# Adapter attention, cluster-gated feed-forward and state-space mixer block

A Trainium2 kernel in Tile, and a series of changes to it. Each change is traced through the code, then its result is given.

The kernel keeps `x`, eight tiles of 128 tokens by 512 channels, in SBUF and updates it in place through attention with an adapter, a feed-forward step and a state-space mixer. Projections split each fp32 operand into two `F32R` parts, and `mm3` accumulates three products in PSUM, which the scalar and vector engines then read out. In the mixer, `cum` holds running sums of `da` within chunks of 128 tokens; `differences` turns them into decay exponents from `cumd` in DRAM, read along the free axis, and `col_t` in SBUF, one value per partition. Each of the 64 channel blocks is weighted, multiplied on the tensor engine and gated, and all but the last are spilled to DRAM for the output projection. Tracked reads and writes of tiles place the semaphores, and the `bufs` of each tag bound how many tiles are live.

## The inputs

The reference program's inputs, by name, type and shape:

~~~text
L0_attn_a_x: float32 [4, 256, 512]
L0_attn_a_w_attn: float32 [1536, 512]
L0_attn_a_w_proj: float32 [512, 512]
L0_attn_a_adapter_wte: float32 [10, 512]
L0_attn_a_gating: float32 [1]
L0_attn_b_in_proj_w: float32 [18560, 512]
L0_attn_b_conv_w: float32 [10240, 1, 4]
L0_attn_b_conv_b: float32 [10240]
L0_attn_b_dt_bias: float32 [128]
L0_attn_b_A_log: float32 [128]
L0_attn_b_D: float32 [128]
L0_attn_b_norm_w: float32 [8192]
L0_attn_b_out_w: float32 [512, 8192]
L0_ffn_weight: float32 [512, 512]
L0_ffn_bias: float32 [512]
L0_ffn_centroids: float32 [64, 512]
L0_ffn_assignments: int32 [512]
~~~

## The kernel

This version passes the check below. Parts that the changes do not touch are left out, as marked.

~~~python
from contextlib import ExitStack
import numpy as np
import concourse.bass as bass
import concourse.tile as tile
from concourse import mybir
from concourse._compat import with_exitstack
F32 = mybir.dt.float32
F32R = mybir.dt.float32r
BF16 = mybir.dt.bfloat16
I32 = mybir.dt.int32
U32 = mybir.dt.uint32
AF = mybir.ActivationFunctionType
ALU = mybir.AluOpType
AX = mybir.AxisListType
PSUM = bass.MemoryType.PSUM
DRAM = bass.MemoryType.DRAM
P = 128
B, L, C = 4, 256, 512
NT = B * L
TT = NT // P
KC = C // P
NH, HD = 32, 16
NA = 10
H, PD, N, G = 128, 64, 128, 8
INTER = H * PD
NB = INTER // P
GB = NB // G
NCL = 64
FH = (NCL + C) // 2
EPS = 1e-5
COLS = {}
# ... lines 32 to 37 left out
NCOL = _at
NCOL_KEEP = COLS["ident"][1]
NCOL_ATTN = COLS["bdv"][1]
def constants():
    c = np.zeros((P, NCOL), np.float32)
    def put(name, v):
        c[: v.shape[0], COLS[name][0] : COLS[name][1]] = v
# ... lines 45 to 69 left out
):
    nc = tc.nc
    load = nc.sync.dma_start
    keep = ctx.enter_context(tc.tile_pool(name="keep", bufs=1))
    dram = ctx.enter_context(tc.tile_pool(name="dram", bufs=1, space=DRAM))
    x = keep.tile([P, TT, C], F32, name="x")
    con = keep.tile([P, NCOL_KEEP], F32, name="con")
    ident = con[:, : COLS["ident"][1]]
    eps = keep.tile([P, 1], F32, name="eps")
    nc.vector.memset(eps, EPS)
    ones = keep.tile([P, P], F32, name="ones")
    nc.vector.memset(ones, 1.0)
    stat = ctx.enter_context(tc.tile_pool(name="stat", bufs=4))
    def split(hl, v):
        nc.scalar.copy(hl[0], v)
        nc.vector.tensor_tensor(hl[1], v, hl[0].bitcast(F32), ALU.subtract)
    def mm3(o, ls, rs, first=True, last=True):
        n = len(ls)
        for k in range(n):
            (lh, ll), (rh, rl) = ls[k], rs[k]
            nc.tensor.matmul(o, lh, rh, start=(first and k == 0), stop=False)
            nc.tensor.matmul(o, lh, rl, start=False, stop=False)
            nc.tensor.matmul(o, ll, rh, start=False, stop=(last and k == n - 1))
    class Norm:
        def __init__(self, name):
            self.mv = keep.tile([P, TT, 2], F32, name=f"{name}mv")
            self.rstd = keep.tile([P, TT], F32, name=f"{name}rs")
        def stats(self, t):
            st = stat.tile([P, 6], F32, name="st", tag="st")
            nc.vector.bn_stats(st, x[:, t, :])
            nc.vector.bn_aggr(self.mv[:, t, :], st)
        def root(self, a, b):
            r = self.rstd[:, a:b]
            nc.scalar.activation(r, self.mv[:, a:b, 1], AF.Sqrt, bias=eps)
            nc.vector.reciprocal(r, r)
        def turned(self, t, xn, tr, xs):
            nc.vector.tensor_scalar(
                xn, x[:, t, :], self.mv[:, t, 0:1], self.rstd[:, t : t + 1],
                ALU.subtract, ALU.mult,
            )
            for k in range(KC):
                nc.tensor.transpose(tr[:, k, :], xn[:, k * P : (k + 1) * P], ident)
            split(xs, tr)
    class Feed:
        def __init__(self, name, w1, p2):
            self.norm = Norm(name)
            self.name, self.p2 = name, p2
            t = lambda n, s, d=F32: w1.tile(s, d, name=f"{name}{n}")
            self.bias = t("b", [P, C])
            load(self.bias, ffb.to_broadcast([P, C]))
            idx = t("i", [NCL, 1])
            load(idx, cst[:NCL, COLS["idx"][0] : COLS["idx"][1]])
            asg_i = t("a", [NCL, C], I32)
            load(asg_i, asg.to_broadcast([NCL, C]))
            self.onehot = t("o", [NCL, C], BF16)
            nc.vector.tensor_scalar(self.onehot, asg_i, idx, None, ALU.is_equal)
            self.w = [t(f"w{j}", [P, KC, 2, FH], F32R) for j in range(2)]
            for k in range(KC):
                r = p2.tile([P, 2, FH], F32, name=f"{name}r", tag="fr")
                load(r, ffw[:, k])
                split([v[:, k] for v in self.w], r)
            self.new = t("x", [P, TT, C])
            self.hits = t("h", [P, NCL])
            nc.gpsimd.memset(self.hits, 0.0)
        def tile(self, t, xs, halves):
            p2 = self.p2
            pa, pb = halves
            for j, o in enumerate(halves):
                mm3(o, [[v[:, k, :] for v in xs] for k in range(KC)],
                    [[v[:, k, j, :] for v in self.w] for k in range(KC)])
            small = lambda n, w: p2.tile([P, w], F32, name=f"{self.name}{n}", tag=f"f{n}")
            nm = small("nm", 1)
            nc.vector.tensor_reduce(nm, pa[:, :NCL], AX.X, ALU.max, negate=True)
            nc.vector.tensor_scalar(nm, nm, 10.0, None, ALU.mult)
            e, se = small("e", NCL), small("se", 1)
            nc.scalar.activation(e, pa[:, :NCL], AF.Exp, bias=nm, scale=10.0, accum_out=se)
            nc.vector.reciprocal(se, se)
            hit, sel = small("hit", NCL), small("sel", 1)
            nc.vector.tensor_scalar(hit, e, se, 0.01, ALU.mult, ALU.is_gt)
            nc.vector.tensor_reduce(sel, hit, AX.X, ALU.max)
            nc.vector.tensor_tensor(self.hits, self.hits, hit, ALU.max)
            new = self.new[:, t, :]
            m = FH - NCL
            nc.vector.tensor_tensor(new[:, :m], pa[:, NCL:], self.bias[:, :m], ALU.add)
            nc.vector.tensor_tensor(new[:, m:], pb, self.bias[:, m:], ALU.add)
            nc.vector.scalar_tensor_tensor(new, new, sel, x[:, t, :], ALU.mult, ALU.add)
        def select(self, cnt, rows):
            nc.tensor.matmul(cnt, self.hits, ones, start=True, stop=True)
            csel = self.p2.tile([NCL, P], BF16, name=f"{self.name}c", tag="fc")
            nc.vector.tensor_scalar(csel, cnt, 0.5, None, ALU.is_gt)
            nc.tensor.matmul(rows, csel, self.onehot, start=True, stop=True)
            self.mask = rows.bitcast(U32)
        def take(self, t):
            nc.vector.copy_predicated(x[:, t, :], self.mask, self.new[:, t, :])
    def attention(later):
        with ExitStack() as es:
            inner = ExitStack()
            pool = lambda name, bufs, **kw: es.enter_context(tc.tile_pool(name=name, bufs=bufs, **kw))
            w1 = pool("a_w", 1)
            p1 = pool("a1", 1)
            p2 = pool("a2", 2)
            p3 = pool("a3", 3)
            ps = pool("a_m", 2, space=PSUM)
            ps_s = pool("a_s", 3, space=PSUM)
            ps_t = pool("a_t", 2, space=PSUM)
            ps_y = pool("a_y", 1, space=PSUM)
            acon = w1.tile([P, NCOL_ATTN - NCOL_KEEP], F32, name="acon")
            col = lambda name: acon[:, COLS[name][0] - NCOL_KEEP : COLS[name][1] - NCOL_KEEP]
            rot = col("rot").rearrange("p (c f s d) -> p c f s d", c=2, f=2, s=2)
            identb = w1.tile([P, P], BF16, name="identb")
            negb = w1.tile([P, P], BF16, name="negb")
            gate_s = w1.tile([P, 1], F32, name="gate_s")
            wp_s = [w1.tile([P, KC, C], F32R, name=f"wp{j}") for j in range(2)]
            norm = Norm("a")
            def weights(w, src, tag):
                for k in range(0, KC, 2):
                    r = p2.tile([P, 2, C], F32, name="ar", tag=tag)
                    load(r, src[:, k : k + 2, :])
                    for j in range(2):
                        split([v[:, k + j, :] for v in w], r[:, j, :])
            def normed(norm, t):
                xn = p1.tile([P, C], F32, name="axn", tag="axn")
                tr = ps.tile([P, KC, P], F32, name="tr", tag="m")
                xs = [p2.tile([P, KC, P], F32R, name=f"axs{j}", tag=f"axs{j}") for j in range(2)]
                norm.turned(t, xn, tr, xs)
                return xs
            def projected(xs, w):
                pq = ps.tile([P, C], F32, name="pq", tag="m")
                mm3(pq, [[v[:, k, :] for v in xs] for k in range(KC)],
                    [[v[:, k, :] for v in w] for k in range(KC)])
                return pq
            def rotated(pq, c, f, name):
# ... lines 202 to 205 left out
                t1 = p2.tile([P, NH, HD], F32, name="t1", tag="t1")
                nc.vector.tensor_tensor(t1, pv, cos, ALU.mult)
                t2 = p1.tile([P, NH, HD], F32, name="t2", tag="t2")
# ... lines 209 to 211 left out
                r = p2.tile([P, NH, HD], F32, name=name, tag=name)
                nc.gpsimd.tensor_tensor(r, t1, t2, ALU.add)
                return r
            NS = 3
            stacks = [[w1.tile([P, 8, 4, HD], F32R, name=f"st{f}{i}") for i in range(NS)] for f in range(2)]
            for f in range(2):
                for v in stacks[f]:
                    nc.gpsimd.memset(v.bitcast(F32), 0.0)
            turn_at = [0, 0]
            HI = (slice(0, 2), slice(0, 3, 2))
            LO = (2, 1)
            def stacked(src, f, n=P):
                st = stacks[f][turn_at[f] % NS]
                turn_at[f] += 1
                v = src.unsqueeze(2)
                nc.scalar.copy(st[:n, :, HI[f], :], v.to_broadcast([n, 8, 2, HD]))
                nc.gpsimd.tensor_tensor(
                    st[:n, :, LO[f], :], src, st[:n, :, 0, :].bitcast(F32), ALU.subtract
                )
                return st.rearrange("p h s d -> p (h s d)").bitcast(F32)
            wte_s = p1.tile([P, KC, 80], F32, name="wte_s", tag="t2")
            wt = [p1.tile([P, KC, 80], F32R, name=f"wt{j}") for j in range(2)]
            akbd = w1.tile([P, 4, 4, 2 * NA], F32R, name="akbd")
            def adapter_weights():
                pk = ps.tile([80, C], F32, name="pk", tag="m")
                mm3(pk, [[v[:, k, :] for v in wt] for k in range(KC)],
                    [[v[:, k, :] for v in wk_s] for k in range(KC)])
                ak = p2.tile([80, NH, HD], F32, name="ak", tag="t1")
                bdk = col("bdk")[:20].unsqueeze(1).unsqueeze(3).to_broadcast([20, NH // 2, 2, HD])
                nc.vector.tensor_tensor(
                    ak[:20].rearrange("p (b e) d -> p b e d", e=2),
                    pk[:20].rearrange("p (b e d) -> p b e d", e=2, d=HD), bdk, ALU.mult,
                )
                for q in range(4):
                    s = stacked(ak[:20, q * 8 : q * 8 + 8, :], 1, 20)
                    tr = ps.tile([P, 4, 2 * NA], F32, name="tra", tag="m")
                    for j in range(4):
                        nc.tensor.transpose(tr[:, j, :], s[:20, j * P : (j + 1) * P], ident[:20, :20])
                    nc.scalar.copy(akbd[:, q], tr)
            avbd = w1.tile([80, 4, P], F32, name="avbd")
            def adapter_values():
                pv = ps.tile([80, C], F32, name="pv", tag="m")
                mm3(pv, [[v[:, k, :] for v in wt] for k in range(KC)],
                    [[v[:, k, :] for v in wv_s] for k in range(KC)])
                nc.vector.tensor_tensor(
                    avbd,
                    pv.rearrange("p (s c) -> p s c", s=4),
                    col("bdv")[:80].unsqueeze(1).to_broadcast([80, 4, P]),
                    ALU.mult,
                )
            vs = [w1.tile([P, 2, C + HD], F32, name=f"av{i}") for i in range(2)]
# ... lines 263 to 265 left out
            def prepared(b):
                xs = []
                for c in range(2):
                    xs.append(normed(norm, 2 * b + c))
                    yield
                    for f, w in ((0, wq_s), (1, wk_s)):
                        qk[b, c, f] = rotated(projected(xs[c], w), c, f, f"r{f}{c}")
                        yield
                for c in range(2):
                    nc.scalar.copy(vs[b % 2][:, c, :C], projected(xs[c], wv_s))
                    yield
            def pieces(b, q):
                out = []
                for f in range(2):
                    o = p2.tile([P, 4, L], F32R, name=f"pc{f}", tag=f"pc{f}")
                    for c in range(2):
                        s = stacked(qk[b, c, f][:, q * 8 : q * 8 + 8, :], f)
                        tr = ps.tile([P, 4, P], F32, name="trp", tag="m")
# ... lines 284 to 289 left out
            def adapter_scores(b, q):
                pa = ps.tile([P, 2, 8, NA], F32, name="pa", tag="m")
                for c in range(2):
                    for j in range(4):
                        nc.tensor.matmul(
                            pa[:, c, 2 * j : 2 * j + 2, :].rearrange("p h a -> p (h a)"),
                            turned_[b, q][0][:, j, c * P : (c + 1) * P], akbd[:, q, j, :], start=True, stop=True,
                        )
                nc.scalar.copy(state[b]["as"][:, :, q * 8 : q * 8 + 8, :], pa)
            state = {}
            def begin(b):
                state[b] = {
                    "as": p2.tile([P, 2, NH, NA], F32, name="as"),
                    "rs": p2.tile([P, 2, NH], F32, name="rs"),
                    "y": p1.tile([P, 2, C], F32, name="y"),
                    "ya": p1.tile([P, 2, C], F32, name="ya"),
                    "yT": [p1.tile([P, KC, L], F32R, name=f"yT{j}") for j in range(2)],
                }
            def scores(b, u):
                qT, kT = turned_[b, u // 2]
                rs = state[b]["rs"]
                es_ = [p2.tile([P, 4, (c + 1) * P], F32, name=f"e{c}", tag=f"e{c}") for c in range(2)]
                for c in range(2):
                    n = (c + 1) * P
                    for pr in range(2):
                        rows = slice(64 * pr, 64 * pr + 64)
                        sc = ps_s.tile([P, 2, L], F32, name="sc", tag="sc")
                        for j in range(2):
                            blk = (u % 2) * 2 + j
                            nc.tensor.matmul(
                                sc[:, j, :], qT[rows, blk, c * P : (c + 1) * P], kT[rows, blk, :],
                                start=True, stop=False,
                            )
                            nc.tensor.matmul(
                                sc[:, j, n - P : n], identb, negb, start=False, stop=True
                            )
                        nm = p3.tile([P, 2], F32, name="nmx", tag="nmx")
                        nc.vector.tensor_reduce(nm, sc[:, :, :n], AX.X, ALU.max, negate=True)
                        for j in range(2):
                            h = 4 * u + 2 * j + pr
                            nc.scalar.activation(
                                es_[c][:, 2 * j + pr, :], sc[:, j, :n], AF.Exp,
                                bias=nm[:, j : j + 1], accum_out=rs[:, c, h : h + 1],
                            )
                return es_
            def turn(es_):
                e0, e1 = (
                    p2.tile([P, 4, (2 - c) * P], F32, name=f"eT{c}", tag=f"eT{c}") for c in range(2)
                )
                for src, k, dst in (
                    (es_[0], 0, e0[:, :, :P]), (es_[1], 0, e0[:, :, P:]), (es_[1], 1, e1)
                ):
                    pt = ps_t.tile([P, 4, P], F32, name="ptr", tag="pt")
                    for j in range(4):
                        nc.tensor.transpose(pt[:, j, :], src[:, j, k * P : (k + 1) * P], ident)
                    nc.vector.tensor_copy(dst, pt)
                return e0, e1
            def weigh(b, u, eT):
                v = vs[b % 2]
                py = ps_y.tile([P, L], F32, name="py", tag="py")
# ... lines 350 to 361 left out
                ys = p2.tile([P, L], F32, name="ys")
                nc.scalar.copy(ys, py)
                return ys
            def gathered(b, u, ys):
                tr = ps.tile([P, 2, 4, 32], F32, name="try", tag="m")
                for c in range(2):
                    nc.tensor.transpose(
                        tr[:, c].rearrange("p h d -> p (h d)"), ys[:, c * P : (c + 1) * P], ident
                    )
                st = state[b]
                ry = p2.tile([P, 2, 4], F32, name="ry")
                nc.vector.reciprocal(ry, st["rs"][:, :, 4 * u : 4 * u + 4])
                nc.vector.tensor_tensor(
                    st["y"][:, :, 64 * u : 64 * u + 64].rearrange("p c (h d) -> p c h d", h=4),
                    tr[:, :, :, :HD], ry.unsqueeze(3).to_broadcast([P, 2, 4, HD]), ALU.mult,
                )
            def adapted(b):
                st = state[b]
                sc = st["as"].rearrange("p c h a -> p (c h) a")
                wide = lambda v: v.unsqueeze(2).to_broadcast([P, 2 * NH, NA])
                nm = p1.tile([P, 2 * NH], F32, name="anm")
                nc.vector.tensor_reduce(nm, sc, AX.X, ALU.max, negate=True)
                nc.gpsimd.tensor_tensor(sc, sc, wide(nm), ALU.add)
                nc.scalar.activation(sc, sc, AF.Exp, scale=float(4.0 / np.sqrt(np.float32(C))))
                sa = p1.tile([P, 2 * NH], F32, name="asum")
                nc.vector.tensor_reduce(sa, sc, AX.X, ALU.add)
                nc.vector.reciprocal(sa, sa)
                nc.vector.tensor_scalar(sa, sa, gate_s, None, ALU.mult)
                nc.gpsimd.tensor_tensor(sc, sc, wide(sa), ALU.mult)
                yield
                for c in range(2):
                    pt = ps.tile([80, 4, P], F32, name="pt", tag="m")
                    for s in range(4):
                        h = c * NH + s * 8
                        nc.tensor.transpose(
                            pt[:, s, :], sc[:, h : h + 8, :].rearrange("p h a -> p (h a)"), ident
                        )
                    paT = p1.tile([80, 4, P], F32, name="paT")
                    nc.scalar.copy(paT, pt)
                    pa = ps.tile([P, C], F32, name="pya", tag="m")
                    for s in range(4):
                        nc.tensor.matmul(
                            pa[:, s * P : (s + 1) * P], paT[:, s, :], avbd[:, s, :],
                            start=True, stop=True,
                        )
                    nc.scalar.copy(st["ya"][:, c, :], pa)
                    yield
            def closed(b, k):
                st = state[b]
                y = st["y"][:, :, k * P : (k + 1) * P]
                nc.vector.tensor_tensor(y, y, st["ya"][:, :, k * P : (k + 1) * P], ALU.add)
                tr = ps.tile([P, L], F32, name="try2", tag="m")
                for c in range(2):
                    nc.tensor.transpose(tr[:, c * P : (c + 1) * P], y[:, c, :], ident)
                split([v[:, k, :] for v in st["yT"]], tr)
            def ended(b):
                st = state.pop(b)
                for c in range(2):
                    po = ps.tile([P, C], F32, name="po", tag="m")
                    cs = slice(c * P, (c + 1) * P)
                    mm3(po, [[v[:, k, cs] for v in st["yT"]] for k in range(KC)],
                        [[v[:, k, :] for v in wp_s] for k in range(KC)])
                    t = 2 * b + c
                    nc.vector.tensor_tensor(x[:, t, :], x[:, t, :], po, ALU.add)
            def fed(f, t):
                xs = normed(f.norm, t)
                yield
                where = (ps, "m") if t < 6 else (ps_s, "sc")
                f.tile(t, xs, [where[0].tile([P, FH], F32, name="pd", tag=where[1]) for _ in range(2)])
                yield
            xv = x_in.rearrange("(t p) c -> p t c", p=P)
            load(x[:, 0:2, :], xv[:, 0:2, :])
            load(con, cst[:, :NCOL_KEEP])
            wpool = inner.enter_context(tc.tile_pool(name="a_p", bufs=1))
            wq_s, wk_s, wv_s = (
                [wpool.tile([P, KC, C], F32R, name=f"{v}{j}") for j in range(2)] for v in ("wq", "wk", "wv")
            )
            for t in range(2):
                norm.stats(t)
            norm.root(0, 2)
            weights(wq_s, wq, "pc0")
            load(acon, cst[:, NCOL_KEEP:NCOL_ATTN])
            weights(wk_s, wk, "pc1")
            weights(wv_s, wv, "pc0")
            load(x[:, 2:TT, :], xv[:, 2:TT, :])
            load(gate_s, gating.to_broadcast([P, 1]))
            load(wte_s, wte)
            nc.gpsimd.tensor_copy(identb, ident)
            nc.gpsimd.tensor_copy(negb, col("neg"))
            for _ in prepared(0):
                pass
# ... lines 453 to 457 left out
            def adapter():
                split(wt, wte_s)
                adapter_weights()
                adapter_scores(0, 0)
                yield
                adapter_values()
                yield
            n = B * 8
            es_, eTs, yss = {}, {}, {}
            feed = None
            for i in range(n + 3):
                if i < n:
# ... lines 470 to 477 left out
                    if u == 6:
# ... lines 479 to 504 left out
                if i == n - 8:
                    inner.close()
                    feed = Feed("f", *(
                        later.enter_context(tc.tile_pool(name=f"f{v}", bufs=v, side="right", reuse_waits="tile"))
# ... lines 509 to 524 left out
    def mixer(feed, later):
        with ExitStack() as es, ExitStack() as inner:
            pool = lambda name, bufs, **kw: es.enter_context(tc.tile_pool(name=name, bufs=bufs, **kw))
            inside = lambda name, bufs, **kw: inner.enter_context(tc.tile_pool(name=name, bufs=bufs, **kw))
# ... lines 529 to 535 left out
            ps_y = es_y.enter_context(tc.tile_pool(name="m_y", bufs=1, space=PSUM, side="right", **freed))
            ps_p = es_p.enter_context(tc.tile_pool(name="m_p", bufs=2, space=PSUM, **freed))
            NW = win.shape[0]
            raws, pieces = {}, {}
            xs = [w1.tile([P, KC, NT], F32R, name=f"mx{i}") for i in range(2)]
            def fetch(i):
                if i < NW and i not in raws:
                    raws[i] = pw.tile([P, KC, P], F32, name="wr", tag="wr", bufs=3)
                    load(raws[i], win[i])
            def prepare(i):
                for n in range(i, i + 3):
                    fetch(n)
                if i < NW and i not in pieces:
                    pieces[i] = [pw.tile([P, KC, P], F32R, name=f"w{j}", tag=f"w{j}") for j in range(2)]
                    split(pieces[i], raws.pop(i))
            def project(w):
                pp = ps_p.tile([P, NT], F32, name="pp", tag="pp")
                for half in range(2):
                    cols = slice(half * 512, half * 512 + 512)
                    mm3(pp[:, cols], [[v[:, k, :] for v in w] for k in range(KC)],
                        [[v[:, k, cols] for v in xs] for k in range(KC)])
                return pp
            wdt_s = pw.tile([P, KC, P], F32, name="wdt_s", tag="wr", bufs=3)
            load(wdt_s, wdt)
            wd = [pw.tile([P, KC, P], F32R, name=f"wd{i}", tag=f"w{i}") for i in range(2)]
            split(wd, wdt_s)
            tri = w1.tile([P, 3 * P], F32, name="tri")
            load(tri, cst[:, COLS["tri"][0] : COLS["tri"][1]])
            dtb_s = w1.tile([P, 1], F32, name="dtb_s")
            load(dtb_s, dtb)
            a_s = w1.tile([P, 1], F32, name="a_s")
# ... lines 567 to 570 left out
            cw_s = w1.tile([P, NB + 2 * G, 4], F32, name="cw_s")
            load(cw_s, cw)
            cb_s = w1.tile([P, NB + 2 * G], F32, name="cb_s")
            load(cb_s, cb)
            nw_s = w0.tile([P, NB], F32, name="nw_s")
            load(nw_s, nw)
            dh = w1.tile([P, NB], F32, name="dh")
            load(dh, dskip)
            mnorm = Norm("m")
            feed.select(
                ps.tile([NCL, P], F32, name="cnt", tag="m"),
                ps_y.tile([P, B * L], F32, name="msk", tag="pyy")[:, :C],
            )
            for half in range(2):
                ts = range(half * 4, half * 4 + 4)
                for t in ts:
                    feed.take(t)
                    mnorm.stats(t)
                mnorm.root(half * 4, half * 4 + 4)
                for t in ts:
                    xn = po_.tile([P, C], F32, name="mxn", tag="wor", bufs=2)
                    tr = ps.tile([P, KC, P], F32, name="tr", tag="m")
                    mnorm.turned(t, xn, tr, [v[:, :, t * P : (t + 1) * P] for v in xs])
            later.close()
            p2 = inside("m2", 2, **freed)
            cumd = dram.tile([H, NT], F32, name="cumd")
            col_t = w1.tile([P, H, B, 3], F32, name="col_t")
            dt_t = w1.tile([P, TT, H], F32, name="dt_t")
            pp = project(wd)
            reset = p2.tile([P, NT], F32, name="reset", tag="sq")[:, :512]
            nc.gpsimd.memset(reset, 1.0)
            nc.gpsimd.memset(reset.rearrange("p (c i) -> p c i", i=P)[:, :, 0:1], 0.0)
            for half in range(2):
                hs = slice(half * 512, half * 512 + 512)
                qs = slice(half * 4, half * 4 + 4)
                bs = slice(half * 2, half * 2 + 2)
                dtile = lambda n, j: po_.tile([P, 512], F32, name=n, tag=f"wo{j}", bufs=GB)
# ... lines 608 to 616 left out
                nc.vector.tensor_tensor(s, s, e, ALU.mult)
                nc.vector.scalar_tensor_tensor(s, s, 1.0, e, ALU.add, ALU.mult)
                nc.vector.tensor_tensor(s, s, lg, ALU.subtract)
                nc.vector.scalar_tensor_tensor(s, e, 0.01, s, ALU.is_lt, ALU.mult)
                nc.vector.tensor_tensor(lg, lg, s, ALU.add)
                dt = dtile("ddt", 1)
                nc.vector.scalar_tensor_tensor(dt, v, 0.0, lg, ALU.max, ALU.add)
                nc.vector.tensor_scalar(dt, dt, 0.0, None, ALU.max)
                da = dtile("dda", 1)
                nc.vector.tensor_scalar(da, dt, a_s, -1.0, ALU.mult, ALU.mult)
                cum = dtile("dcum", 1)
                nc.vector.tensor_tensor_scan(cum, reset, da, 0.0, ALU.mult, ALU.add)
                load(cumd[:, hs], cum)
                suf = dtile("dsuf", 1)[:, : 2 * P].rearrange("p (b i) -> p b i", b=2)
                first = cum.rearrange("p (b c i) -> p b c i", b=2, c=2)[:, :, 0, :]
                nc.vector.tensor_tensor(
                    suf, first, first[:, :, P - 1 : P].to_broadcast([P, 2, P]), ALU.subtract
                )
                tr = ps.tile([P, 4, P], F32, name="trd", tag="m")
                for q in range(4):
                    nc.tensor.transpose(tr[:, q, :], cum[:, q * P : (q + 1) * P], ident)
                nc.scalar.copy(
                    col_t[:, :, bs, 0:2].rearrange("p h b c -> p b c h"),
                    tr.rearrange("p (b c) h -> p b c h", b=2),
                )
                tr = ps.tile([P, 2, P], F32, name="trs", tag="m")
                for q in range(2):
                    nc.tensor.transpose(tr[:, q, :], suf[:, q, :], ident)
                nc.scalar.copy(col_t[:, :, bs, 2].rearrange("p h b -> p b h"), tr)
                tr = ps.tile([P, 4, P], F32, name="trd", tag="m")
                for q in range(4):
                    nc.tensor.transpose(tr[:, q, :], dt[:, q * P : (q + 1) * P], ident)
                nc.scalar.copy(dt_t[:, qs, :], tr)
            def conv(pp, ch, tag, bufs):
                acc = (po_ if tag == "gb" else p2).tile([P, NT], F32, name="acc", tag=tag, bufs=bufs)
                nc.scalar.activation(
                    acc, pp, AF.Identity, bias=cb_s[:, ch : ch + 1], scale=cw_s[:, ch, 3:4]
                )
                av = acc.rearrange("p (b t) -> p b t", b=B)
# ... lines 656 to 664 left out
            def scores(bt, ct):
                gm = p2.tile([P, B, 3, P], F32, name="gm", tag="gm")
                for b in range(B):
                    pg = ps.tile([P, 3, P], F32, name="pg", tag="m")
                    k0, k1 = bt[:, b * L : b * L + P], bt[:, b * L + P : (b + 1) * L]
                    q1 = ct[:, b * L + P : (b + 1) * L]
                    nc.tensor.matmul(
                        pg[:, 0:2, :].rearrange("p s i -> p (s i)"), k0, ct[:, b * L : (b + 1) * L],
                        start=True, stop=True,
                    )
                    nc.tensor.matmul(pg[:, 2, :], k1, q1, start=True, stop=True)
                    nc.vector.tensor_tensor(gm[:, b], pg, tri.rearrange("p (s i) -> p s i", s=3), ALU.mult)
                return gm
            def rows(h):
                r = p2.tile([P, NT], F32, name="r", tag="r", bufs=2)
                load(r, cumd[h : h + 1, :].to_broadcast([P, NT]))
                return r
            def differences(h, r):
                e = p2.tile([P, B, 3, P], F32, name="em", tag="em")
                rv = r.rearrange("p (b c i) -> p b c i", b=B, c=2)
                for b in range(B):
                    for c in range(2):
                        nc.vector.tensor_scalar(
                            e[:, b, 2 * c, :], rv[:, b, c, :], col_t[:, h, b, c : c + 1], 0.0,
                            ALU.subtract, ALU.min,
                        )
                nc.vector.tensor_tensor(
                    e[:, :, 1, :], rv[:, :, 1, :],
                    col_t[:, h, :, 2:3].to_broadcast([P, B, P]), ALU.subtract,
                )
                nc.scalar.activation(e, e, AF.Exp)
                return e
            def weighted(e, gm):
                nc.vector.tensor_tensor(e, e, gm, ALU.mult)
            def turned(n, x2):
                xd = p2.tile([P, TT, P], F32, name="xd", tag="xd", bufs=1)
                for half in range(2):
                    hs = slice(half * 4, half * 4 + 4)
                    tr = ps.tile([P, 4, P], F32, name="trx", tag="m")
                    for q in range(4):
                        c = half * 4 + q
                        nc.tensor.transpose(tr[:, q, :], x2[:, c * P : (c + 1) * P], ident)
                    nc.scalar.copy(xd[:, hs, :], tr)
                xv = xd.rearrange("p c (h d) -> p c h d", h=2)
                (nc.gpsimd if n < NB - 1 else nc.vector).tensor_tensor(
                    xv, xv, dt_t[:, :, 2 * n : 2 * n + 2].unsqueeze(3).to_broadcast([P, TT, 2, PD]),
                    ALU.mult,
                )
                return xd
            def product(xd, es2):
                py = ps_y.tile([P, B, L], F32, name="pyy", tag="pyy")
                for b in range(B):
                    for k in range(2):
                        for hh in range(2):
                            d = slice(hh * PD, (hh + 1) * PD)
                            nc.tensor.matmul(
                                py[d, b, k * P :], xd[:, 2 * b + k, d],
                                es2[hh][:, b, 2 * k : 2 if k == 0 else 3, :].rearrange("p s i -> p (s i)"),
                                start=(k == 0), stop=(k == 1),
                            )
                return py
            def gated(n, x2, gt, py, sq):
                gb = po_.tile([P, NT], F32, name="gb", tag="gb", bufs=3)
                nc.vector.scalar_tensor_tensor(
                    gb, x2, dh[:, n : n + 1], py.rearrange("p b t -> p (b t)"), ALU.mult, ALU.add
                )
                nc.vector.tensor_tensor(gb, gb, gt, ALU.mult)
                if n < NB - 1:
                    load(spill[(n // GB) % 2][n % GB], gb)
                else:
                    last.append(gb)
                if sq is None:
                    sq = p2.tile([P, NT], F32, name="sq", tag="sq")
                    nc.scalar.activation(sq, gb, AF.Square)
                else:
                    s1 = p2.tile([P, NT], F32, name="s1", tag="s1", bufs=1)
                    nc.scalar.activation(s1, gb, AF.Square)
                    (nc.gpsimd if n < NB - 1 else nc.vector).tensor_tensor(sq, sq, s1, ALU.add)
                return sq
            last = []
            spill = [dram.tile([GB, P, NT], F32, name=f"spill{i}") for i in range(2)]
            def out_weights(g, k):
                r = po_.tile([P, C], F32, name="wor", tag="wor", bufs=2)
                load(r, wout[g * GB + k])
                n = g * GB + k
                w = [po_.tile([P, C], F32R, name=f"wo{j}", tag=f"wo{j}", bufs=GB) for j in range(2)]
                nc.scalar.activation(w[0], r, AF.Copy, scale=nw_s[:, n : n + 1])
                nc.vector.scalar_tensor_tensor(
                    w[1], r, nw_s[:, n : n + 1], w[0].bitcast(F32), ALU.mult, ALU.subtract
                )
                return w
            def root(sq):
                pq = ps.tile([P, TT], F32, name="pqs", tag="m")
                for t in range(TT):
                    nc.tensor.matmul(
                        pq[:, t : t + 1], sq[:, t * P : (t + 1) * P], ones[:, 0:1], start=True, stop=True
                    )
                rg = po_.tile([P, TT], F32, name="rg", tag="rg")
                nc.scalar.activation(rg, pq, AF.Sqrt, bias=eps, scale=1.0 / (GB * P))
                nc.vector.reciprocal(rg, rg)
                return rg
            def recall(g, t, half):
                r = po_.tile([P, 4, P], F32, name="gr", tag="gr", bufs=2)
                s = [po_.tile([P, 4, P], F32R, name=f"gh{j}", tag=f"gh{j}", bufs=3) for j in range(2)]
                ts = slice(t * P, (t + 1) * P)
                n = 3 if half == 1 and g == G - 1 else 4
                load(r[:, :n, :], spill[g % 2][half * 4 : half * 4 + n, :, ts].rearrange("k p t -> p k t"))
                split([v[:, :n, :] for v in s], r[:, :n, :])
                if n < 4:
                    split([v[:, n, :] for v in s], last[0][:, ts])
                return s
            def partial(po, g, hl, half):
                ks = range(half * 4, half * 4 + 4)
                mm3(po, [[v[:, k % 4, :] for v in hl] for k in ks], [wos[g][k] for k in ks],
                    half == 0, half == 1)
            def scaled(g, t, po):
                nc.vector.scalar_tensor_tensor(
                    x[:, t, :], po, rgs[g][:, t : t + 1], x[:, t, :], ALU.mult, ALU.add
                )
# ... lines 784 to 791 left out
            def projected(kind, n):
                i = at[kind, n]
                prepare(i + 1)
                prepare(i + 2)
                return project(pieces.pop(i))
# ... lines 797 to 802 left out
            PER = {1: 2, 2: 2, 3: 2, 4: 1, 5: 1}
            for i in range(NB + 1):
# ... lines 805 to 813 left out
                if i < NB:
                    pp = projected("g", i)
                    gt = p2.tile([P, NT], F32, name="gt", tag="gt", bufs=1)
# ... lines 817 to 826 left out
                for _ in range(PER.get(gi, 0)):
                    if recalled:
                        q, t, hl = recalled.pop(0)
                        po = ps.tile([P, C], F32, name="pog", tag="m")
# ... lines 831 to 853 left out
            def begun(t):
                pos[t] = ps_o.tile([P, C], F32, name="pog", tag="po")
                partial(pos[t], G - 1, recall(G - 1, t, 0), 0)
# ... lines 857 to 866 left out
            def fed(t):
                feed.tile(t, turned_.pop(t), [ps_d.tile([P, FH], F32, name="pd", tag="pd") for _ in range(2)])
            for t in range(TT):
# ... lines 870 to 878 left out
                xn = f2.tile([P, C], F32, name="gxn", tag="gxn")
                tr = ps.tile([P, KC, P], F32, name="tr", tag="m")
                turned_[t] = [f2.tile([P, KC, P], F32R, name=f"gxs{j}", tag=f"gxs{j}") for j in range(2)]
                feed.norm.turned(t, xn, tr, turned_[t])
            fed(TT - 1)
            feed.select(ps.tile([NCL, P], F32, name="cnt", tag="m"), ps.tile([P, C], F32, name="msk", tag="m"))
# ... lines 885 to 889 left out
def arrange(inputs):
    f = {k[3:]: np.asarray(v) for k, v in inputs.items()}
    def turned(w):
        return np.ascontiguousarray(w.T.reshape(-1, P, w.shape[0]).transpose(1, 0, 2))
    wa = f["attn_a_w_attn"]
    wte = np.tile(f["attn_a_adapter_wte"], (8, 1))
# ... lines 896 to 931 left out
def kernel(**inputs):
# ... lines 933 to 936 left out
    for name, a in arrange(inputs).items():
        arrays[f"in_{name}_dram"] = a
        args.append(
            nc.dram_tensor(
# ... lines 941 to 943 left out
    args.append(nc.dram_tensor("out_0_dram", (NT, C), F32, kind="ExternalOutput").ap())
# ... lines 945 to 949 left out
~~~

## The check

Each version is built for the chip and then run in the instruction-level simulator with its race detector on. The run must end, and the outputs must be finite and agree with the reference within bounds. A version can fail by a data race (a PSUM bank conflict among them), a semaphore race, a deadlock, NaN or inf, wrong values, a read of memory that it has not written, or a refusal by the build. The simulator fills memory that was never written with NaN and refuses most reads of bytes that still belong to an earlier tile. Tile gives a tile its slot at its first write; tiles of one tag take their slots in the order in which the code first writes them, while other ready work may be reordered; a deadlock over slots is found when the kernel is built.

## Change 1, to the kernel above

~~~diff
--- before.py
+++ after.py
@@ -680,19 +680,22 @@
                 load(r, cumd[h : h + 1, :].to_broadcast([P, NT]))
                 return r
             def differences(h, r):
-                e = p2.tile([P, B, 3, P], F32, name="em", tag="em")
+                e = p2.tile([P, B, 3, P], F32, name="em", tag="em", bufs=3)
                 rv = r.rearrange("p (b c i) -> p b c i", b=B, c=2)
                 for b in range(B):
-                    for c in range(2):
-                        nc.vector.tensor_scalar(
-                            e[:, b, 2 * c, :], rv[:, b, c, :], col_t[:, h, b, c : c + 1], 0.0,
-                            ALU.subtract, ALU.min,
-                        )
-                nc.vector.tensor_tensor(
-                    e[:, :, 1, :], rv[:, :, 1, :],
-                    col_t[:, h, :, 2:3].to_broadcast([P, B, P]), ALU.subtract,
-                )
-                nc.scalar.activation(e, e, AF.Exp)
+                    nc.vector.tensor_scalar(
+                        e[:, b, 2, :], rv[:, b, 1, :], col_t[:, h, b, 1:2], 0.0,
+                        ALU.subtract, ALU.min,
+                    )
+                nc.gpsimd.affine_select(
+                    rv[:, :, 0, :], rv[:, :, 0, :], pattern=[[0, B], [1, P]],
+                    compare_op=ALU.is_ge, fill=-1e30, base=0, channel_multiplier=-1,
+                )
+                for b in range(B):
+                    nc.scalar.activation(e[:, b, 1, :], rv[:, b, 1, :], AF.Exp, bias=col_t[:, h, b, 2:3])
+                nc.scalar.activation(e[:, :, 2, :], e[:, :, 2, :], AF.Exp)
+                for b in range(B):
+                    nc.scalar.activation(e[:, b, 0, :], rv[:, b, 0, :], AF.Exp, bias=col_t[:, h, b, 0:1])
                 return e
             def weighted(e, gm):
                 nc.vector.tensor_tensor(e, e, gm, ALU.mult)
@@ -704,12 +707,12 @@
                     for q in range(4):
                         c = half * 4 + q
                         nc.tensor.transpose(tr[:, q, :], x2[:, c * P : (c + 1) * P], ident)
-                    nc.scalar.copy(xd[:, hs, :], tr)
-                xv = xd.rearrange("p c (h d) -> p c h d", h=2)
-                (nc.gpsimd if n < NB - 1 else nc.vector).tensor_tensor(
-                    xv, xv, dt_t[:, :, 2 * n : 2 * n + 2].unsqueeze(3).to_broadcast([P, TT, 2, PD]),
-                    ALU.mult,
-                )
+                    nc.vector.tensor_tensor(
+                        xd[:, hs, :].rearrange("p c (h d) -> p c h d", h=2),
+                        tr.rearrange("p c (h d) -> p c h d", h=2),
+                        dt_t[:, hs, 2 * n : 2 * n + 2].unsqueeze(3).to_broadcast([P, 4, 2, PD]),
+                        ALU.mult,
+                    )
                 return xd
             def product(xd, es2):
                 py = ps_y.tile([P, B, L], F32, name="pyy", tag="pyy")
@@ -737,9 +740,8 @@
                     sq = p2.tile([P, NT], F32, name="sq", tag="sq")
                     nc.scalar.activation(sq, gb, AF.Square)
                 else:
-                    s1 = p2.tile([P, NT], F32, name="s1", tag="s1", bufs=1)
-                    nc.scalar.activation(s1, gb, AF.Square)
-                    (nc.gpsimd if n < NB - 1 else nc.vector).tensor_tensor(sq, sq, s1, ALU.add)
+                    nc.scalar.activation(x2, gb, AF.Square)
+                    (nc.gpsimd if n < NB - 1 else nc.vector).tensor_tensor(sq, sq, x2, ALU.add)
                 return sq
             last = []
             spill = [dram.tile([GB, P, NT], F32, name=f"spill{i}") for i in range(2)]
~~~

The change has `differences` form most exponents with `affine_select` and activation biases, gives `em` three buffers, multiplies by `dt_t` straight from PSUM, and squares into `x2`. Two things are to be checked: whether `col_t` holds, for slots 0 and 2, the values that must be added as `bias`, and whether every reader of `x2` is done with its old contents before `AF.Square` overwrites it.

`da` is `dt`, clamped to at least 0, times `a_s` times -1.0, a decay, so `cum` falls along each chunk of 128 tokens. `col_t` slot 0 is a copy of `cum`; slot 2 is a copy of `suf`, `first` minus the chunk's last value, hence never negative. The replaced lines subtract both. The Trainium skill's ScalarE page gives an activation as `func(scale * in + bias)`, so the bias is added.

`AF.Exp, bias=col_t[:, h, b, 2:3]` on `rv[:, b, 1, :]` therefore takes cum_i + (first_j - last), where the decay is cum_i - (first_j - last). At i = j = 0, equal steps s give -s + 127s = 126s. Nothing clamps it, and s = 0.71 gives 89.5, past the fp32 limit of about 88.7: inf. Slot 0 is a second fault: cum_i + cum_j is wrong but never positive, so its exponential stays finite.

In `gated`, `x2` is read into `gb` together with `py`, which descends from the transposes of `x2`. `AF.Square` reads `gb`, so its write follows those reads. The slot 2 exponent breaks.

Verdict: it produces NaN or inf.

Result: the version produced NaN or inf.

~~~text
NonfiniteError: dt.float32@r_5155_set+128:[[1024, 128], [1, 128]]_acted has 1292 nonfinite elements, 7.8857421875%
~~~

## Change 2, to the kernel above

~~~diff
--- before.py
+++ after.py
@@ -704,12 +704,12 @@
                     for q in range(4):
                         c = half * 4 + q
                         nc.tensor.transpose(tr[:, q, :], x2[:, c * P : (c + 1) * P], ident)
-                    nc.scalar.copy(xd[:, hs, :], tr)
-                xv = xd.rearrange("p c (h d) -> p c h d", h=2)
-                (nc.gpsimd if n < NB - 1 else nc.vector).tensor_tensor(
-                    xv, xv, dt_t[:, :, 2 * n : 2 * n + 2].unsqueeze(3).to_broadcast([P, TT, 2, PD]),
-                    ALU.mult,
-                )
+                    nc.vector.tensor_tensor(
+                        xd[:, hs, :].rearrange("p c (h d) -> p c h d", h=2),
+                        tr.rearrange("p c (h d) -> p c h d", h=2),
+                        dt_t[:, hs, 2 * n : 2 * n + 2].unsqueeze(3).to_broadcast([P, 4, 2, PD]),
+                        ALU.mult,
+                    )
                 return xd
             def product(xd, es2):
                 py = ps_y.tile([P, B, L], F32, name="pyy", tag="pyy")
@@ -737,9 +737,8 @@
                     sq = p2.tile([P, NT], F32, name="sq", tag="sq")
                     nc.scalar.activation(sq, gb, AF.Square)
                 else:
-                    s1 = p2.tile([P, NT], F32, name="s1", tag="s1", bufs=1)
-                    nc.scalar.activation(s1, gb, AF.Square)
-                    (nc.gpsimd if n < NB - 1 else nc.vector).tensor_tensor(sq, sq, s1, ALU.add)
+                    nc.scalar.activation(x2, gb, AF.Square)
+                    (nc.gpsimd if n < NB - 1 else nc.vector).tensor_tensor(sq, sq, x2, ALU.add)
                 return sq
             last = []
             spill = [dram.tile([GB, P, NT], F32, name=f"spill{i}") for i in range(2)]
~~~

The change multiplies the transposed `tr` by `dt_t` on the vector engine while moving it into `xd`, and replaces the tile `s1` with `x2` as the destination of the square. Two things are to be checked: whether no reader needs the old contents of `x2` after `gated` writes it, and whether each half of `xd` pairs with the matching `hs` rows of `dt_t`.

`turned` and `gated` take `x2`. In `turned` eight transposes read it into `tr`, which becomes `xd`, and `product` turns `xd` into `py`. In `gated` the `scalar_tensor_tensor` that writes `gb` reads both `x2`, for the `dh` skip, and `py`. `nc.scalar.activation(x2, gb, AF.Square)` reads `gb`, so it follows that instruction and, through `py`, all eight transposes. The add into `sq` then reads the squares. It needs only them and the `sq` passed in, so holding the slot of `x2` that long waits for no later tile.

In `turned`, chunk c = half * 4 + q lands in `tr[:, q, :]` with tokens on partitions. `hs` is 0:4 or 4:8 on both `xd` and `dt_t`, and `dt_t[:, qs, :]` was filled from transposes of `dt` chunk by chunk under the same index. Heads 2n and 2n + 1 each meet 64 columns; n = 63 ends at 128 = `H`. `tr` is 4 * 128 * 4 = 2048 bytes, one bank, and the only PSUM input; a vector instruction may take one. Both halves are written before `product` reads `xd`.

Verdict: it passes the check.

Result: the version passed the check.

## Change 3, on top of change 2

~~~diff
--- before.py
+++ after.py
@@ -90,14 +90,17 @@
             nc.tensor.matmul(o, lh, rh, start=(first and k == 0), stop=False)
             nc.tensor.matmul(o, lh, rl, start=False, stop=False)
             nc.tensor.matmul(o, ll, rh, start=False, stop=(last and k == n - 1))
+    def warmed(o, vs):
+        for v in vs:
+            nc.tensor.matmul(o[:, : v.shape[1]], ones, v, start=True, stop=True)
     class Norm:
         def __init__(self, name):
             self.mv = keep.tile([P, TT, 2], F32, name=f"{name}mv")
             self.rstd = keep.tile([P, TT], F32, name=f"{name}rs")
-        def stats(self, t):
+        def stats(self, t, pin=lambda ins: ins):
             st = stat.tile([P, 6], F32, name="st", tag="st")
-            nc.vector.bn_stats(st, x[:, t, :])
-            nc.vector.bn_aggr(self.mv[:, t, :], st)
+            pin(nc.vector.bn_stats(st, x[:, t, :]))
+            pin(nc.vector.bn_aggr(self.mv[:, t, :], st))
         def root(self, a, b):
             r = self.rstd[:, a:b]
             nc.scalar.activation(r, self.mv[:, a:b, 1], AF.Sqrt, bias=eps)
@@ -159,8 +162,8 @@
             nc.vector.tensor_scalar(csel, cnt, 0.5, None, ALU.is_gt)
             nc.tensor.matmul(rows, csel, self.onehot, start=True, stop=True)
             self.mask = rows.bitcast(U32)
-        def take(self, t):
-            nc.vector.copy_predicated(x[:, t, :], self.mask, self.new[:, t, :])
+        def take(self, t, pin=lambda ins: ins):
+            pin(nc.vector.copy_predicated(x[:, t, :], self.mask, self.new[:, t, :]))
     def attention(later):
         with ExitStack() as es:
             inner = ExitStack()
@@ -229,7 +232,8 @@
                     st[:n, :, LO[f], :], src, st[:n, :, 0, :].bitcast(F32), ALU.subtract
                 )
                 return st.rearrange("p h s d -> p (h s d)").bitcast(F32)
-            wte_s = p1.tile([P, KC, 80], F32, name="wte_s", tag="t2")
+            wte_s = p1.tile([P, 2, C], F32, name="wte_s", tag="ya")
+            wte_s = wte_s.rearrange("p c f -> p (c f)")[:, : KC * 80].rearrange("p (k a) -> p k a", k=KC)
             wt = [p1.tile([P, KC, 80], F32R, name=f"wt{j}") for j in range(2)]
             akbd = w1.tile([P, 4, 4, 2 * NA], F32R, name="akbd")
             def adapter_weights():
@@ -302,7 +306,7 @@
                     "as": p2.tile([P, 2, NH, NA], F32, name="as"),
                     "rs": p2.tile([P, 2, NH], F32, name="rs"),
                     "y": p1.tile([P, 2, C], F32, name="y"),
-                    "ya": p1.tile([P, 2, C], F32, name="ya"),
+                    "ya": p1.tile([P, 2, C], F32, name="ya", tag="ya"),
                     "yT": [p1.tile([P, KC, L], F32R, name=f"yT{j}") for j in range(2)],
                 }
             def scores(b, u):
@@ -318,10 +322,11 @@
                             blk = (u % 2) * 2 + j
                             nc.tensor.matmul(
                                 sc[:, j, :], qT[rows, blk, c * P : (c + 1) * P], kT[rows, blk, :],
-                                start=True, stop=False,
+                                start=(j == 0), stop=False,
                             )
+                        for j in range(2):
                             nc.tensor.matmul(
-                                sc[:, j, n - P : n], identb, negb, start=False, stop=True
+                                sc[:, j, n - P : n], identb, negb, start=False, stop=(j == 1)
                             )
                         nm = p3.tile([P, 2], F32, name="nmx", tag="nmx")
                         nc.vector.tensor_reduce(nm, sc[:, :, :n], AX.X, ALU.max, negate=True)
@@ -430,8 +435,10 @@
                 f.tile(t, xs, [where[0].tile([P, FH], F32, name="pd", tag=where[1]) for _ in range(2)])
                 yield
             xv = x_in.rearrange("(t p) c -> p t c", p=P)
-            load(x[:, 0:2, :], xv[:, 0:2, :])
+            load(x[:, 0, :], xv[:, 0, :])
+            load(x[:, 1, :], xv[:, 1, :])
             load(con, cst[:, :NCOL_KEEP])
+            warmed(ps.tile([P, C], F32, name="warm", tag="m"), [ones] * 10)
             wpool = inner.enter_context(tc.tile_pool(name="a_p", bufs=1))
             wq_s, wk_s, wv_s = (
                 [wpool.tile([P, KC, C], F32R, name=f"{v}{j}") for j in range(2)] for v in ("wq", "wk", "wv")
@@ -584,8 +591,11 @@
             for half in range(2):
                 ts = range(half * 4, half * 4 + 4)
                 for t in ts:
-                    feed.take(t)
-                    mnorm.stats(t)
+                    pin = {"pin": tc.keep_in_program_order} if half else {}
+                    feed.take(t, **pin)
+                    mnorm.stats(t, **pin)
+                    if not half:
+                        warmed(ps.tile([P, C], F32, name="warm", tag="m"), [x[:, t, :]])
                 mnorm.root(half * 4, half * 4 + 4)
                 for t in ts:
                     xn = po_.tile([P, C], F32, name="mxn", tag="wor", bufs=2)
@@ -630,15 +640,17 @@
                 suf = dtile("dsuf", 1)[:, : 2 * P].rearrange("p (b i) -> p b i", b=2)
                 first = cum.rearrange("p (b c i) -> p b c i", b=2, c=2)[:, :, 0, :]
                 nc.vector.tensor_tensor(
-                    suf, first, first[:, :, P - 1 : P].to_broadcast([P, 2, P]), ALU.subtract
+                    suf, first[:, :, P - 1 : P].to_broadcast([P, 2, P]), first, ALU.subtract
                 )
                 tr = ps.tile([P, 4, P], F32, name="trd", tag="m")
                 for q in range(4):
                     nc.tensor.transpose(tr[:, q, :], cum[:, q * P : (q + 1) * P], ident)
-                nc.scalar.copy(
-                    col_t[:, :, bs, 0:2].rearrange("p h b c -> p b c h"),
-                    tr.rearrange("p (b c) h -> p b c h", b=2),
-                )
+                tv = tr.rearrange("p (b c) h -> p b c h", b=2)
+                for c in range(2):
+                    nc.scalar.activation(
+                        col_t[:, :, bs, c].rearrange("p h b -> p b h"), tv[:, :, c, :],
+                        AF.Copy, scale=(-1.0, 1.0)[c],
+                    )
                 tr = ps.tile([P, 2, P], F32, name="trs", tag="m")
                 for q in range(2):
                     nc.tensor.transpose(tr[:, q, :], suf[:, q, :], ident)
~~~

The change adds warming matmuls and pinned ordering, moves `wte_s` to tag `ya`, regroups the `sc` matmul flags, and reverses the signs of `suf` and of slot 0 of `col_t`. Two things are to be checked: whether `differences` uses `col_t` with the signs now stored, and whether the matmuls into `sc[:, 1, :]` overwrite stale data without their own `start=True`.

`differences` is left as it was: it subtracts `col_t` slots 0 and 1 with `ALU.subtract, ALU.min` against 0.0, and subtracts slot 2 for `e[:, :, 1, :]` with no clamp. `da` is a clamped `dt` times `a_s` times -1.0, a decay, so `cum` falls along a chunk. The new `suf` is the chunk's last value minus `first`, never positive.

Subtracting it gives cum_i + first_j - last where the decay is cum_i - first_j + last. At i = j = 0, equal steps s give -s + 127s = 126s; s = 0.71 gives 89.5, past the fp32 limit of about 88.7, and `nc.scalar.activation(e, e, AF.Exp)` writes inf. Slot 0 is a second fault: it now holds -cum_j, so cum_i + cum_j is clamped at 0 and gives finite, wrong weights.

`sc` is 2 * 256 * 4 = 2048 bytes, one bank. By the Trainium skill's PSUM page, the `start=True` at j = 0 clears the written-bits of the whole bank on the four quadrants it writes. The j = 1 product therefore overwrites, and the mask products add. That place holds.

Verdict: it produces NaN or inf.

Result: the version produced NaN or inf.

~~~text
NonfiniteError: dt.float32@em_5255_set:[[1536, 128], [1, 1536]]_acted has 4737 nonfinite elements, 2.40936279296875%
~~~

## Change 4, on top of change 2

~~~diff
--- before.py
+++ after.py
@@ -90,14 +90,17 @@
             nc.tensor.matmul(o, lh, rh, start=(first and k == 0), stop=False)
             nc.tensor.matmul(o, lh, rl, start=False, stop=False)
             nc.tensor.matmul(o, ll, rh, start=False, stop=(last and k == n - 1))
+    def warmed(o, vs):
+        for v in vs:
+            nc.tensor.matmul(o[:, : v.shape[1]], ones, v, start=True, stop=True)
     class Norm:
         def __init__(self, name):
             self.mv = keep.tile([P, TT, 2], F32, name=f"{name}mv")
             self.rstd = keep.tile([P, TT], F32, name=f"{name}rs")
-        def stats(self, t):
+        def stats(self, t, pin=lambda ins: ins):
             st = stat.tile([P, 6], F32, name="st", tag="st")
-            nc.vector.bn_stats(st, x[:, t, :])
-            nc.vector.bn_aggr(self.mv[:, t, :], st)
+            pin(nc.vector.bn_stats(st, x[:, t, :]))
+            pin(nc.vector.bn_aggr(self.mv[:, t, :], st))
         def root(self, a, b):
             r = self.rstd[:, a:b]
             nc.scalar.activation(r, self.mv[:, a:b, 1], AF.Sqrt, bias=eps)
@@ -159,8 +162,8 @@
             nc.vector.tensor_scalar(csel, cnt, 0.5, None, ALU.is_gt)
             nc.tensor.matmul(rows, csel, self.onehot, start=True, stop=True)
             self.mask = rows.bitcast(U32)
-        def take(self, t):
-            nc.vector.copy_predicated(x[:, t, :], self.mask, self.new[:, t, :])
+        def take(self, t, pin=lambda ins: ins):
+            pin(nc.vector.copy_predicated(x[:, t, :], self.mask, self.new[:, t, :]))
     def attention(later):
         with ExitStack() as es:
             inner = ExitStack()
@@ -229,7 +232,8 @@
                     st[:n, :, LO[f], :], src, st[:n, :, 0, :].bitcast(F32), ALU.subtract
                 )
                 return st.rearrange("p h s d -> p (h s d)").bitcast(F32)
-            wte_s = p1.tile([P, KC, 80], F32, name="wte_s", tag="t2")
+            wte_s = p1.tile([P, 2, C], F32, name="wte_s", tag="ya")
+            wte_s = wte_s.rearrange("p c f -> p (c f)")[:, : KC * 80].rearrange("p (k a) -> p k a", k=KC)
             wt = [p1.tile([P, KC, 80], F32R, name=f"wt{j}") for j in range(2)]
             akbd = w1.tile([P, 4, 4, 2 * NA], F32R, name="akbd")
             def adapter_weights():
@@ -302,7 +306,7 @@
                     "as": p2.tile([P, 2, NH, NA], F32, name="as"),
                     "rs": p2.tile([P, 2, NH], F32, name="rs"),
                     "y": p1.tile([P, 2, C], F32, name="y"),
-                    "ya": p1.tile([P, 2, C], F32, name="ya"),
+                    "ya": p1.tile([P, 2, C], F32, name="ya", tag="ya"),
                     "yT": [p1.tile([P, KC, L], F32R, name=f"yT{j}") for j in range(2)],
                 }
             def scores(b, u):
@@ -318,10 +322,11 @@
                             blk = (u % 2) * 2 + j
                             nc.tensor.matmul(
                                 sc[:, j, :], qT[rows, blk, c * P : (c + 1) * P], kT[rows, blk, :],
-                                start=True, stop=False,
+                                start=(j == 0), stop=False,
                             )
+                        for j in range(2):
                             nc.tensor.matmul(
-                                sc[:, j, n - P : n], identb, negb, start=False, stop=True
+                                sc[:, j, n - P : n], identb, negb, start=False, stop=(j == 1)
                             )
                         nm = p3.tile([P, 2], F32, name="nmx", tag="nmx")
                         nc.vector.tensor_reduce(nm, sc[:, :, :n], AX.X, ALU.max, negate=True)
@@ -430,8 +435,10 @@
                 f.tile(t, xs, [where[0].tile([P, FH], F32, name="pd", tag=where[1]) for _ in range(2)])
                 yield
             xv = x_in.rearrange("(t p) c -> p t c", p=P)
-            load(x[:, 0:2, :], xv[:, 0:2, :])
+            load(x[:, 0, :], xv[:, 0, :])
+            load(x[:, 1, :], xv[:, 1, :])
             load(con, cst[:, :NCOL_KEEP])
+            warmed(ps.tile([P, C], F32, name="warm", tag="m"), [ones] * 10)
             wpool = inner.enter_context(tc.tile_pool(name="a_p", bufs=1))
             wq_s, wk_s, wv_s = (
                 [wpool.tile([P, KC, C], F32R, name=f"{v}{j}") for j in range(2)] for v in ("wq", "wk", "wv")
@@ -584,8 +591,11 @@
             for half in range(2):
                 ts = range(half * 4, half * 4 + 4)
                 for t in ts:
-                    feed.take(t)
-                    mnorm.stats(t)
+                    pin = {"pin": tc.keep_in_program_order} if half else {}
+                    feed.take(t, **pin)
+                    mnorm.stats(t, **pin)
+                    if not half:
+                        warmed(ps.tile([P, C], F32, name="warm", tag="m"), [x[:, t, :]])
                 mnorm.root(half * 4, half * 4 + 4)
                 for t in ts:
                     xn = po_.tile([P, C], F32, name="mxn", tag="wor", bufs=2)
@@ -680,19 +690,22 @@
                 load(r, cumd[h : h + 1, :].to_broadcast([P, NT]))
                 return r
             def differences(h, r):
-                e = p2.tile([P, B, 3, P], F32, name="em", tag="em")
+                e = p2.tile([P, B, 3, P], F32, name="em", tag="em", bufs=3)
                 rv = r.rearrange("p (b c i) -> p b c i", b=B, c=2)
                 for b in range(B):
-                    for c in range(2):
-                        nc.vector.tensor_scalar(
-                            e[:, b, 2 * c, :], rv[:, b, c, :], col_t[:, h, b, c : c + 1], 0.0,
-                            ALU.subtract, ALU.min,
-                        )
-                nc.vector.tensor_tensor(
-                    e[:, :, 1, :], rv[:, :, 1, :],
-                    col_t[:, h, :, 2:3].to_broadcast([P, B, P]), ALU.subtract,
-                )
-                nc.scalar.activation(e, e, AF.Exp)
+                    nc.vector.tensor_scalar(
+                        e[:, b, 2, :], rv[:, b, 1, :], col_t[:, h, b, 1:2], 0.0,
+                        ALU.subtract, ALU.min,
+                    )
+                nc.gpsimd.affine_select(
+                    rv[:, :, 0, :], rv[:, :, 0, :], pattern=[[0, B], [1, P]],
+                    compare_op=ALU.is_ge, fill=-1e30, base=0, channel_multiplier=-1,
+                )
+                for b in range(B):
+                    nc.scalar.activation(e[:, b, 1, :], rv[:, b, 1, :], AF.Exp, bias=col_t[:, h, b, 2:3])
+                nc.scalar.activation(e[:, :, 2, :], e[:, :, 2, :], AF.Exp)
+                for b in range(B):
+                    nc.scalar.activation(e[:, b, 0, :], rv[:, b, 0, :], AF.Exp, bias=col_t[:, h, b, 0:1])
                 return e
             def weighted(e, gm):
                 nc.vector.tensor_tensor(e, e, gm, ALU.mult)
~~~

The change adds warming matmuls and pinned ordering, moves `wte_s` to tag `ya`, regroups the `sc` matmul flags, and rebuilds `differences` around `affine_select` and activation biases. Two things are to be checked: whether the matmuls into `sc[:, 1, :]` overwrite stale data without their own `start=True`, and whether `col_t` supplies slots 0 and 2 with the sign that an added `bias` requires.

`sc` is [P, 2, L] in fp32: 2 * 256 * 4 = 2048 bytes, one bank. At j = 0 the product has `start=True` and writes all 128 partitions; by the Trainium skill's PSUM page this clears the written-bits of the whole bank on the quadrants written, then sets those of columns 0 to 255. Matmuls complete in program order, so j = 1 finds columns 256 to 511 clear and overwrites them. The mask products come afterwards and add. This place holds.

`da` is a clamped `dt` times `a_s` times -1.0, a decay, so `cum` falls along a chunk. `suf` is still `first` minus the chunk's last value, never negative, and is copied to `col_t` slot 2. The version it starts from subtracts that slot; `AF.Exp, bias=col_t[:, h, b, 2:3]` adds it to `rv[:, b, 1, :]`. At i = j = 0, equal steps s give -s + 127s = 126s, and s = 0.71 gives 89.5, past the fp32 limit of about 88.7: inf. Slot 0, still +`cum`, is a second fault, but cum_i + cum_j is never positive, so its exponential stays finite.

Verdict: it produces NaN or inf.

Result: the version produced NaN or inf.

~~~text
NonfiniteError: dt.float32@r_5175_set+128:[[1024, 128], [1, 128]]_acted has 1292 nonfinite elements, 7.8857421875%
~~~
